# A change to a kernel

A Trainium2 kernel in raw Bass. Each change is traced through the code before it is run; then its result is given, and at the end why.

## The inputs

The reference program's inputs, by name, type and shape:

~~~text
L0_attn_a_x: float32 [16, 512, 256]
L0_attn_a_wq: float32 [256, 256]
L0_attn_a_bq: float32 [256]
L0_attn_a_wk: float32 [256, 256]
L0_attn_a_bk: float32 [256]
L0_attn_a_wv: float32 [256, 256]
L0_attn_a_bv: float32 [256]
L0_attn_a_wo: float32 [256, 256]
L0_attn_a_bo: float32 [256]
L0_attn_b_wq: float32 [256, 256]
L0_attn_b_bq: float32 [256]
L0_attn_b_wk: float32 [256, 256]
L0_attn_b_bk: float32 [256]
L0_attn_b_wv: float32 [256, 256]
L0_attn_b_bv: float32 [256]
L0_attn_b_wo: float32 [256, 256]
L0_attn_b_bo: float32 [256]
L0_attn_b_pw1: float32 [3, 128, 256]
L0_attn_b_pb1: float32 [3, 128]
L0_attn_b_pw2: float32 [3, 16, 128]
L0_attn_b_pb2: float32 [3, 16]
L0_attn_b_sw1: float32 [128, 256]
L0_attn_b_sb1: float32 [128]
L0_attn_b_sw2: float32 [3, 128]
L0_attn_b_sb2: float32 [3]
L0_ffn_Wg: float32 [256, 16]
L0_ffn_w1: float32 [16, 256, 1024]
L0_ffn_w2: float32 [16, 1024, 256]
~~~

## The kernel

This version passes the check below. Parts that the changes do not touch are left out, as marked.

~~~python
from contextlib import ExitStack
import concourse.bass as bass
from concourse import mybir
F32 = mybir.dt.float32
BF16 = mybir.dt.bfloat16
U32 = mybir.dt.uint32
ALU = mybir.AluOpType
ACT = mybir.ActivationFunctionType
AX = mybir.AxisListType
P = 128
BATCH, SEQ, D = 16, 512, 256
HEADS, HD = 16, 16
N_TOK = BATCH * SEQ
TILES = N_TOK // P
DC = D // P
EPS = 1e-5
def wait(eng, sem, value):
    if not isinstance(value, int) or value > 0:
        eng.wait_ge(sem, value)
# ... lines 20 to 58 left out
CH = 8
CHUNKS = TILES // CH
def ln_stats(nc, ch, bn, mean, tmp, done):
    half = lambda i: bn[:, :, i]
    ch.mark(nc.vector.tensor_tensor(mean[:, :], half(1), half(4), ALU.add))
    ch.mark(nc.vector.tensor_tensor(tmp[:, 0, :], half(2), half(5), ALU.add))
    ch.then(nc.vector.tensor_tensor(tmp[:, 1, :], half(1), half(4), ALU.subtract))
    ch.mark(nc.vector.tensor_scalar(mean[:, :], mean[:, :], 0.5, None, ALU.mult))
# ... lines 67 to 69 left out
def split3(nc, ch, rest, part, done):
    for i in range(3):
# ... lines 72 to 74 left out
        else:
            ch.then(copy)
            ch.then(nc.vector.tensor_tensor(rest[:, 1 - i % 2, :], rest[:, i % 2, :], part[:, i, :], ALU.subtract))
# ... lines 78 to 88 left out
BT = SEQ // P
# ... lines 90 to 98 left out
def stage_a(nc, x, wq, bq, wk, bk, wv, bv, wo, bo, tab, wg, tok, rows, out, taken, spare):
# ... lines 100 to 102 left out
    with Stage(nc, "a") as st:
# ... lines 104 to 138 left out
        before = sb("before", [P, P], BF16)
# ... lines 140 to 166 left out
        (w_in, b_in, col_in, tab_in, const, wt_ps, wt_ok, bsplit, bias_in, zeroed, filled,
         var1, sd1, sh1, xs1_ok, xt_ps, xt_ok, k_ps, k_ok, v_ps, v_ok, q_ps, first_ok, row_ok, prod_ok,
         s_ps, e_in, e_out, piece_ok, max_ps, m0_ok, e0_out, part_ok, sum_ps, p_ok,
         pb_ps, pv_dve, pv_act, ctx_ok, c0_ok, o_ps, x1_ok, var2, sd2, sh2, xs2_ok, xt2_ps, xt2_ok,
         lg_ps, ex_in, ex_out, hot_ok, cum_ps, seen_ok, placed, routed, scattered, dch, ach, pch) = [sem(n) for n in (
             "w_in b_in col_in tab_in const wt_ps wt_ok bsplit bias_in zeroed filled "
             "var1 sd1 sh1 xs1_ok xt_ps xt_ok k_ps k_ok v_ps v_ok q_ps first_ok row_ok prod_ok "
             "s_ps e_in e_out piece_ok max_ps m0_ok e0_out part_ok sum_ps p_ok "
             "pb_ps pv_dve pv_act ctx_ok c0_ok o_ps x1_ok var2 sd2 sh2 xs2_ok xt2_ps xt2_ok "
             "lg_ps ex_in ex_out hot_ok cum_ps seen_ok placed routed scattered dve_chain act_chain pool_chain").split()]
# ... lines 177 to 183 left out
        def window(a, lo, dims):
            return bass.AP(tensor=a.tensor, offset=a.offset + lo, ap=[list(a.ap[0])] + dims)
# ... lines 186 to 201 left out
        def _(pool):
            ch = Chain(pool, pch)
# ... lines 204 to 218 left out
            def sums(b, c):
                pool.wait_ge(pv_act, 4 * b + 2 * c + 2)
                wait(pool, o_ps, 2 * b)
# ... lines 222 to 225 left out
            def scatter(b):
                best, rden, idx, place, valid, at, miss = routing(b)
# ... lines 228 to 230 left out
                ch.then(pool.tensor_scalar(at, idx, float(CAP), None, ALU.mult))
                ch.then(pool.tensor_tensor(at, at, place, ALU.add))
                ch.mark(pool.tensor_tensor(pay[:, tile_of(b), GATE], rden, valid, ALU.mult))
                ch.mark(pool.tensor_copy(pay[:, tile_of(b), NUM], num))
                ch.then(pool.tensor_scalar(miss, at, -float(N_TOK), None, ALU.add))
                ch.then(pool.tensor_tensor(miss, miss, num, ALU.subtract))
                ch.then(pool.tensor_tensor(at, miss, valid, ALU.mult))
                ch.then(pool.tensor_scalar(at, at, float(N_TOK), None, ALU.add))
                ch.then(pool.tensor_tensor(at, at, num, ALU.add))
                pool.tensor_copy(slot[:, tile_of(b)], at).then_inc(routed, 1)
# ... lines 241 to 243 left out
                for t in range(BT * b, BT * b + BT):
                    pool.indirect_dma_start(rows[:, :], bass.IndirectOffsetOnAxis(ap=slot[:, t:t + 1], axis=0), pay[:, t, :], None).then_inc(scattered, 16)
# ... lines 246 to 254 left out
        def _(act):
# ... lines 256 to 267 left out
            def normalise1(b):
                act.wait_ge(sh1, b + 1)
                wait(act, xt_ps, b)
                for t in range(BT):
                    last = A(xs1[:, t, :], pay[:, BT * b + t, 0:D], ACT.Identity, scale=ln1[:, 1, t:t + 1], bias=ln1[:, 2, t:t + 1])
                last.then_inc(xs1_ok, 1)
            def turned1(b):
                act.wait_ge(xt_ps, b + 1)
                nc.scalar.copy(xT[:, :, :], p_w[:, :, :]).then_inc(xt_ok, 1)
            def keys(b, c):
                wait(act, prod_ok, 2 * b)
                act.wait_ge(k_ps, 2 * b + DC - c)
                A(kT[:, c, REACH:REACH + SEQ], p_w[:, c, :], ACT.Identity, bias=bcol[:, c:c + 1]).then_inc(k_ok, 1)
            def values(b):
                wait(act, pv_dve, 4 * (b - 1))
                for c in range(DC):
                    act.wait_ge(v_ps, 2 * b + DC - c)
                    A(vT[:, b % 2, c, REACH:REACH + SEQ], p_w[:, c, :], ACT.Identity, bias=bcol[:, DC + c:DC + c + 1],
                      accum_out=vsum[:, b % 2, c:c + 1]).then_inc(v_ok, 1)
            def first_keys(b, c):
                wait(act, s_ps, b)
# ... lines 289 to 291 left out
                A(prod[:, c, OFF, :], p_w[:, c, :], ACT.Copy, scale=kT[:, c, REACH:REACH + 1]).then_inc(first_ok, 1)
            def first_queries(b):
                ch.settle()
                for c in range(DC):
                    last = A(prod[:, c, OFF + 1, :], kT[:, c, REACH:REACH + SEQ], ACT.Copy, scale=q0[:, c:c + 1])
                last.then_inc(row_ok, 1)
            def broad(b, f):
# ... lines 299 to 301 left out
                for s, scale in ((S_FIRST, vT[:, b % 2, c, REACH:REACH + 1]), (S_MEAN, vsum[:, b % 2, c:c + 1])):
                    last = A(by_piece(pv[:, c, s, :])[:, :, u, :], p_b[:, :, s * PT:(s + 1) * PT], ACT.Copy, scale=scale)
# ... lines 304 to 307 left out
            def exponentials0(b):
                act.wait_ge(m0_ok, b + 1)
                A(e0[:, :], s7[:, OFF + 1, :], ACT.Exp, bias=rw[:, 3:4]).then_inc(e0_out, 1)
# ... lines 311 to 313 left out
            def normalise2(b):
                act.wait_ge(sh2, b + 1)
                wait(act, xt2_ps, b)
                for t in range(BT):
                    row = pay[:, BT * b + t, :]
                    last = A(xs2[:, t, :], row[:, 0:D], ACT.Identity, scale=row[:, RSTD:RSTD + 1], bias=shift2[:, t:t + 1])
# ... lines 320 to 328 left out
            for i in range(4):
                act.wait_ge(wt_ps, i + 1)
                A(wT[:, :, i * D:(i + 1) * D], p_b[:, i, :].rearrange("p (c n) -> p c n", c=DC), ACT.Copy, scale=0.25 if i == 0 else 1.0).then_inc(wt_ok, 1)
# ... lines 332 to 373 left out
        def _(dve):
            ch = Chain(dve, dch)
# ... lines 376 to 393 left out
            def products(b, c):
                dve.wait_ge(first_ok, 2 * b + c + 1)
                wait(dve, s_ps, b)
                V.tensor_tensor(prod[:, c, 0:OFF, :], p_w[:, c, :].unsqueeze(1).to_broadcast([P, OFF, SEQ]),
                                window(kT[:, c, :], 0, [[1, OFF], [1, SEQ]]), ALU.mult).then_inc(prod_ok, 1)
            def context(b, f):
# ... lines 400 to 402 left out
                wait(dve, ctx_ok, 2 * (b - 1) + c + 1)
# ... lines 404 to 413 left out
            def scores(b):
# ... lines 415 to 421 left out
                V.tensor_tensor(e6[:, :, :], s7[:, 0:OFF + 1, :], each(den), ALU.subtract).then_inc(e_in, 1)
# ... lines 423 to 457 left out
            def choose(b):
                best, rden, idx, place, valid, at, miss = routing(b)
                dve.wait_ge(lg_ps, b + 1)
                wait(dve, routed, b - 1)
                lg = by_tile(p_o[:, 0:BT * EXPERTS])
                ch.then(V.tensor_reduce(one(best), lg, AX.X, ALU.max))
                V.tensor_tensor(ex[:, :, :], lg, by_tok(best), ALU.subtract).then_inc(ex_in, 1)
# ... lines 465 to 470 left out
            def settle_places(b):
                best, rden, idx, place, valid, at, miss = routing(b)
# ... lines 473 to 535 left out
            ch.then(V.tensor_tensor(spare[:, 0, :, :], spare[:, 0, :, :], spare[:, 1, :, :], ALU.subtract))
        @block.tensor
        def _(pe):
# ... lines 539 to 545 left out
            def turned1(b):
                pe.wait_ge(xs1_ok, b + 1)
                wait(pe, prod_ok, 2 * b)
                turn(xs1, xt_ps)
            def turned2(b):
# ... lines 551 to 555 left out
                else:
                    wait(pe, xt2_ok, b)
                turn(xs2, xt2_ps)
            def project(at, c):
                for d in range(DC):
                    last = mm(p_w[:, c, :], wT[:, d, at + c * P:at + (c + 1) * P], xT[:, d, :], start=d == 0, stop=d == DC - 1)
                return last
            def keys(b, c):
                pe.wait_ge(xt_ok, b + 1)
                wait(pe, xt2_ok, b - 3)
# ... lines 566 to 574 left out
            def scores(b, c):
                if c == 0:
                    pe.wait_ge(row_ok, b + 1)
                    wait(pe, p_ok, b)
# ... lines 579 to 593 left out
            def broad(b, f):
                c, u = phases[f]
                pe.wait_ge(p_ok, b + 1)
                wait(pe, pv_act, 4 * b + f)
                for j in range(JG):
                    at = slice(32 * j, 32 * j + 32)
                    last = mm(p_b[:, j, :], sel_p[at, f * P:(f + 1) * P], pT[at, :, :].rearrange("p o t -> p (o t)"), start=True, stop=True)
                last.then_inc(pb_ps, 1)
            def answers_(b, i):
                if i == 0:
                    pe.wait_ge(c0_ok, b + 1)
                    wait(pe, hot_ok, b - 1)
                wait(pe, x1_ok, 2 * b + i)
# ... lines 607 to 613 left out
            def logits(b):
                pe.wait_ge(xt2_ok, b + 1)
                wait(pe, placed, b)
# ... lines 617 to 684 left out
def attention_tables(np):
    token = np.arange(SEQ)
    bias = lambda diff: (np.exp(np.float32(-0.5) * (diff / np.float32(2.0)) ** 2)
# ... lines 688 to 701 left out
    for o in range(OFF):
        j = i + o - REACH
        band[:, o, :] = np.where((j >= 0) & (j < SEQ), bias(i - j), np.float32(-1e9))
    band[:, OFF, :] = np.where(i > REACH, bias(i), np.float32(-1e9))
    band[:, OFF + 1, :] = bias(i)
    return np.concatenate([a.reshape(P, -1) for a in (sel_s, sel_p, same_head, piece_of, band)], 1).astype(np.float32)
def stage_experts(nc, name, w1, w2, rows, out, taken, spare, skip):
# ... lines 709 to 711 left out
    with Stage(nc, name) as st:
# ... lines 713 to 726 left out
        (const, xq_ok, xet_ps, xet_act, xet_dve, h_ps, h_act, h_dve, y_ps, y_ok, ye_free, go, dch, pch) = [sem(n) for n in (
            "const xq_ok xet_ps xet_act xet_dve h_ps h_act h_dve y_ps y_ok ye_free go dve_chain pool_chain").split()]
        w_in, xe_in, x_out = [[sem(f"{n}{k}") for k in range(2)] for n in ("w_in", "xe_in", "x_out")]
# ... lines 730 to 732 left out
        def _(sp):
            def weights_in(e, par):
                sp.dma_start(w1_s[:, par, :, :].unsqueeze(1), w1_v[bass.ds(e, 1)].rearrange("e p c f -> p e c f")).then_inc(w_in[par], 16)
                sp.dma_start(w2_s[:, par, :, :].unsqueeze(1), w2_v[bass.ds(e, 1)].rearrange("e p j n -> p e j n")).then_inc(w_in[par], 16)
            def tokens_in(e, par):
                sp.dma_start(xe[:, par, :, :].rearrange("p a n -> p (a n)").unsqueeze(1), rows_v[bass.ds(e, 1)].rearrange("e p n -> p e n")).then_inc(xe_in[par], 16)
# ... lines 739 to 742 left out
            with sp.Fori(0, EXPERTS // 2 - 1) as g:
                for par in range(2):
# ... lines 745 to 747 left out
                    sp.wait_ge(x_out[par], 16 * ET * (g + 1))
                    sp.sem_inc(ye_free, 1)
            for par in range(2):
                sp.wait_ge(x_out[par], 16 * ET * EXPERTS // 2)
        @block.gpsimd
        def _(pool):
            ch = Chain(pool, pch)
# ... lines 755 to 757 left out
            def put(e, par):
                for c in range(ET):
                    pool.wait_ge(y_ok, ET * e + c + 1 + YB)
                    pool.sem_inc(go, 1)
                    at = bass.IndirectOffsetOnAxis(ap=dest[:, par, c:c + 1], axis=0)
                    if skip:
                        dma = pool.indirect_dma_start(out[:, :], at, ye[:, par, c, :], None, bounds_check=N_TOK - 1, oob_is_err=False)
                    else:
                        dma = pool.indirect_dma_start(out[:, :], at, ye[:, par, c, :], None)
                    dma.then_inc(x_out[par], 16)
# ... lines 768 to 781 left out
        def _(dve):
            ch = Chain(dve, dch)
# ... lines 784 to 787 left out
            def enter_expert(e, par, half):
                dve.wait_ge(xe_in[par], 16 * half + 16)
                wait(dve, xet_ps, e)
                for c in range(ET):
                    V.tensor_scalar(xq[:, c, :], xe[:, par, c, 0:D], xe[:, par, c, MEAN:MEAN + 1], xe[:, par, c, RSTD:RSTD + 1],
                                    ALU.subtract, ALU.mult).then_inc(xq_ok, 1)
# ... lines 794 to 802 left out
            def answers_(e, par, half):
                dve.wait_ge(ye_free, e + 1)
                ch.then(V.tensor_tensor(place_t[:, :], xe[:, par, :, NUM], flat(taken[:, bass.ds(e, 1), :]), ALU.mult))
                ch.then(V.tensor_tensor(dest[:, par, :], place_t[:, :], flat(spare[:, 0, bass.ds(e, 1), :]), ALU.add))
# ... lines 807 to 827 left out
        def _(pe):
# ... lines 829 to 836 left out
            def hidden(e, par, half):
# ... lines 838 to 840 left out
                for j in range(FC):
                    wait(pe, (h_act, h_dve)[j % 2], FC // 2 * e + j // 2)
# ... lines 843 to 867 left out
def stage_moe(nc, name, x, wg, w1, w2, tok, rows, out, zero_rows, skip):
# ... lines 869 to 873 left out
    with Stage(nc, name) as st:
        sb, ps, sem = st.sb, st.ps, st.sem
        ident = sb("ident", [P, P])
        before = sb("before", [P, P], BF16)
# ... lines 878 to 913 left out
        (const, tab_in, varok, sdok, shift_ok, normed, xt_ps, xt_ok, lg_ps, ex_in, ex_out, hot_ok, cum_ps, seen_ok,
         routed, zeroed, filled, scattered, xq_ok, xet_ps, xet_act, xet_dve, h_ps, h_act, h_dve, y_ps, y_ok, ye_free, go, dch, pch) = [sem(n) for n in (
             "const tab_in varok sdok shift_ok normed xt_ps xt_ok lg_ps ex_in ex_out hot_ok cum_ps seen_ok "
             "routed zeroed filled scattered xq_ok xet_ps xet_act xet_dve h_ps h_act h_dve y_ps y_ok ye_free go dve_chain pool_chain ").split()]
        loaded, w_in, xe_in, x_out = [[sem(f"{n}{k}") for k in range(2)] for n in (
            "loaded", "w_in", "xe_in", "x_out")]
        YB = 2
        block = st.ctx.enter_context(nc.Block())
        chunk = lambda c: bass.ds(c * CT, CT)
        @block.sync
        def _(sp):
# ... lines 925 to 929 left out
            def weights_in(e, par):
                sp.dma_start(w1_s[:, par, :, :].unsqueeze(1), w1_v[bass.ds(e, 1)].rearrange("e p c f -> p e c f")).then_inc(w_in[par], 16)
                sp.dma_start(w2_s[:, par, :, :].unsqueeze(1), w2_v[bass.ds(e, 1)].rearrange("e p j n -> p e j n")).then_inc(w_in[par], 16)
            def tokens_in(e, par):
                sp.dma_start(xe[:, par, :, :].rearrange("p a n -> p (a n)").unsqueeze(1), rows_v[bass.ds(e, 1)].rearrange("e p n -> p e n")).then_inc(xe_in[par], 16)
# ... lines 935 to 947 left out
            with sp.Fori(0, EXPERTS // 2 - 1) as g:
                for par in range(2):
# ... lines 950 to 952 left out
                    sp.wait_ge(x_out[par], 16 * ET * (g + 1))
                    sp.sem_inc(ye_free, 1)
            for par in range(2):
                sp.wait_ge(x_out[par], 16 * ET * EXPERTS // 2)
        @block.gpsimd
        def _(pool):
            ch = Chain(pool, pch)
# ... lines 960 to 971 left out
            for t in range(TILES):
                pool.wait_ge(routed, t // CT + 2)
                pool.indirect_dma_start(rows[:, :], bass.IndirectOffsetOnAxis(ap=slot[:, t:t + 1], axis=0), pay[:, t, :], None).then_inc(scattered, 16)
            pool.wait_ge(filled, 16 * RC)
            def put(e, par):
                for c in range(ET):
                    pool.wait_ge(y_ok, ET * e + c + 1 + YB)
                    pool.sem_inc(go, 1)
                    at = bass.IndirectOffsetOnAxis(ap=dest[:, par, c:c + 1], axis=0)
                    if skip:
                        dma = pool.indirect_dma_start(out[:, :], at, ye[:, par, c, :], None, bounds_check=N_TOK - 1, oob_is_err=False)
                    else:
                        dma = pool.indirect_dma_start(out[:, :], at, ye[:, par, c, :], None)
                    dma.then_inc(x_out[par], 16)
# ... lines 986 to 989 left out
        def _(act):
# ... lines 991 to 997 left out
            def turned(c):
                for h in range(HT):
                    act.wait_ge(xt_ps, HT * c + h + 1)
                    wait(act, lg_ps, HT * c + h - 1)
                    nc.scalar.copy(xT[:, h, :, :], p_x[:, h, :, :]).then_inc(xt_ok, 1)
            def normalise(c, par):
                act.wait_ge(shift_ok, c + 1)
                wait(act, xt_ps, HT * (c - 1))
                for t in range(CT):
                    row = lambda at, n=1: pay[:, bass.ds(c * CT + t, 1), at:at + n].rearrange("p a n -> p (a n)")
                    nc.scalar.activation(xs[:, par, t, :], row(0, D), ACT.Identity, scale=row(RSTD), bias=shift[:, par, t:t + 1]).then_inc(normed, 1)
# ... lines 1009 to 1011 left out
            def enter(c, par):
                deviation(c, par)
                normalise(c, par)
# ... lines 1015 to 1038 left out
        def _(dve):
            ch = Chain(dve, dch)
# ... lines 1041 to 1043 left out
            best, rden, idx, place, valid, at, miss = (route[:, i, :] for i in range(7))
# ... lines 1045 to 1047 left out
            def stats(c, par, half):
                dve.wait_ge(loaded[par], 16 * half + 16)
                for t in range(CT):
                    ch.mark(V.bn_stats(bn[:, t, :], flat(pay[:, bass.ds(c * CT + t, 1), 0:D])))
# ... lines 1052 to 1057 left out
            def choose(c, par):
# ... lines 1059 to 1061 left out
                V.tensor_tensor(ex[:, par, :, :], lg, by_tok(best), ALU.subtract).then_inc(ex_in, 1)
# ... lines 1063 to 1068 left out
            def settle_places(c, par):
# ... lines 1070 to 1078 left out
                num = toks[:, bass.ds(c * CT, CT)]
                ch.mark(V.tensor_scalar(valid, place, float(CAP), None, ALU.is_lt))
                ch.then(V.scalar_tensor_tensor(at, idx, float(CAP), place, ALU.mult, ALU.add))
                ch.mark(V.tensor_tensor(pay[:, chunk(c), GATE], rden, valid, ALU.mult))
                ch.mark(V.tensor_copy(pay[:, chunk(c), NUM], num))
                ch.then(V.scalar_tensor_tensor(miss, at, -float(N_TOK), num, ALU.add, ALU.subtract))
                ch.then(V.tensor_tensor(at, miss, valid, ALU.mult))
                V.scalar_tensor_tensor(slot[:, chunk(c)], at, float(N_TOK), num, ALU.add, ALU.add).then_inc(routed, 1)
# ... lines 1087 to 1116 left out
            ch.then(V.tensor_tensor(spare[:, 0, :, :], spare[:, 0, :, :], spare[:, 1, :, :], ALU.subtract))
            def enter_expert(e, par, half):
                dve.wait_ge(xe_in[par], 16 * half + 16)
                wait(dve, xet_ps, e)
                for c in range(ET):
                    V.tensor_scalar(xq[:, c, :], xe[:, par, c, 0:D], xe[:, par, c, MEAN:MEAN + 1], xe[:, par, c, RSTD:RSTD + 1],
                                    ALU.subtract, ALU.mult).then_inc(xq_ok, 1)
# ... lines 1124 to 1132 left out
            def answers_(e, par, half):
                dve.wait_ge(ye_free, e + 1)
                ch.then(V.tensor_tensor(place_t[:, :], xe[:, par, :, NUM], flat(taken[:, bass.ds(e, 1), :]), ALU.mult))
                ch.then(V.tensor_tensor(dest[:, par, :], place_t[:, :], flat(spare[:, 0, bass.ds(e, 1), :]), ALU.add))
# ... lines 1137 to 1157 left out
        def _(pe):
            mm = nc.tensor.matmul
            pe.wait_ge(const, 3)
            def turned(c, par):
                for h in range(HT):
                    pe.wait_ge(normed, CT * c + (h + 1) * CT // HT)
                    wait(pe, xt_ok, HT * (c - 1) + h + 1)
# ... lines 1165 to 1167 left out
                    last.then_inc(xt_ps, 1)
# ... lines 1169 to 1211 left out
            def hidden(e, par, half):
# ... lines 1213 to 1215 left out
                for j in range(FC):
                    wait(pe, (h_act, h_dve)[j % 2], FC // 2 * e + j // 2)
# ... lines 1218 to 1276 left out
def stage_b(nc, x, wq, bq, wk, bk, wv, bv, wo, bo, pw1, pb1, pw2, pb2, sw1, sb1, sw2, sb2, parts, out):
# ... lines 1278 to 1281 left out
    with Stage(nc, "b") as st:
# ... lines 1283 to 1289 left out
        after = sb("after", [P, P])
# ... lines 1291 to 1297 left out
        xb = sb("xb", [P, BT, D])
        xr = sb("xr", [P, BT, D])
        stg = sb("stg", [P, BT, D])
# ... lines 1301 to 1325 left out
        mean = sb("mean", [P, TILES])
        rstd = sb("rstd", [P, TILES])
        tmp = qf[:, 0, 0:2 * TILES].rearrange("p (a n) -> p a n", a=2)
        f32 = lambda a: a.rearrange("p h n -> p (h n)").bitcast(F32)
        wn = f32(qs[:, 0, :, :])[:, 0:8 * D].rearrange("p (w o n) -> p w o n", w=4, o=DC)
        hn = f32(qs[:, 0, :, :])[:, 8 * D:12 * D].rearrange("p (w n) -> p w n", w=4)
        hT_ = f32(qs[:, 1, :, :])[:, 0:8 * P].rearrange("p (w c n) -> p w c n", w=4, c=DC)
        pool_ = f32(qs[:, 1, :, :])[:, 8 * P:]
        take = lambda lo, n, parts_=P: pool_[0:parts_, lo:lo + n]
        sel = take(0, 31)
        hb = take(32, 4)
        w2n = take(64, P, POL * HEADS)
        s2n = take(192, P, POL)
        w2T = take(320, POL * HEADS + POL)
        xm = take(384, D, BATCH)
        xmT = take(640, DC * BATCH).rearrange("p (c b) -> p c b", c=DC)
        hid = take(680, 4 * BATCH).rearrange("p (w b) -> p w b", w=4)
        b2 = take(760, POL * HEADS + POL, BATCH)
        gl = take(820, POL * HEADS, BATCH).rearrange("p (a h) -> p a h", a=POL)
        pl = take(880, POL, BATCH)
        gs = take(890, 8, BATCH)
        gate = take(900, HEADS, BATCH)
        gch = take(920, D, BATCH)
        gdiag = take(1180, BATCH * HEADS, BATCH).rearrange("p (b h) -> p b h", b=BATCH)
        p_s = ps("p_s", [P, 3, 512])
        p_t = ps("p_t", [P, 3, 512])
        p_p = ps("p_p", [P, 2, 512])
        loaded = [sem(f"loaded{c}") for c in range(XC)]
# ... lines 1354 to 1365 stand in the diff
        H3 = 3 * HEADS
        H2 = 2 * HEADS
        SH = HEADS // 2
        BACK = (p_s[:, 0, :], p_s[:, 1, :], p_s[:, 2, :], p_t[:, 2, :])
        QK = (p_t[:, 0, :], p_t[:, 1, :], p_s[:, 0, :], p_s[:, 1, :])
        SUF = (p_s[:, 2, :], p_t[:, 2, :], p_t[:, 0, :], p_t[:, 1, :])
        def steps(step):
            step(0, 0, proj=True, s=False, t=False, fin=False)
            step(1, 1, proj=True, s=True, t=False, fin=False)
            step(2, 0, proj=True, s=True, t=True, fin=False)
            for k in range(3, BATCH):
                step(k, k % 2)
            step(BATCH, 0, proj=False)
            step(BATCH + 1, 1, proj=False, s=False)
            step(BATCH + 2, 0, proj=False, s=False, t=False)
        @block.sync
        def _(sp):
            for c in range(CHUNKS):
                if c >= XC:
                    sp.wait_ge(mean_used, c - XC + 1)
                sp.dma_start(xc[:, c % XC, :, :], x_v[:, c * CH:(c + 1) * CH, :]).then_inc(loaded[c % XC], 16)
            sp.dma_start(xb[:, :, :], x_v[:, 0:BT, :]).then_inc(xb_in, 16)
            sp.wait_ge(bsplit, 1)
            sp.wait_ge(const, 6)
            for i in range(3):
                sp.dma_start(bias3[i:i + 1, :], bpart[0:1, i, :]).then_inc(bias_in, 16)
            def step(k, par, proj=True, s=True, t=True, fin=True):
                if proj and k < BATCH - 1:
                    sp.wait_ge(staged, BT * (k + 1))
                    sp.dma_start(xb[:, :, :], x_v[:, bass.ds(BT * (k + 1), BT), :]).then_inc(xb_in, 16)
                if t:
                    sp.wait_ge(mt_ok, k - 1)
                    for i in range(3):
                        sp.dma_start(qs[KR + i:KR + i + 1, par, :, :].rearrange("a h (i n) -> a (h i) n", n=P),
                                     mT[i % 2 * 64:i % 2 * 64 + 64, i // 2, :]).then_inc(m_in, 16)
                if fin:
                    sp.dma_start(xr[:, :, :], x_v[:, bass.ds(BT * (k - 3), BT), :]).then_inc(xr_in, 16)
                if proj:
                    sp.wait_ge(q_parts, k + 1)
                    sp.dma_start(w_view[par], qp[:, :, :, :].rearrange("p i j n -> p (i j) n")).then_inc(parts_out, 16)
                if fin:
                    sp.wait_ge(o_ev, BT * (k - 2))
                    sp.dma_start(o_v[:, bass.ds(BT * (k - 3), BT), :], xr[:, :, :]).then_inc(x_out, 16)
                if proj:
                    sp.wait_ge(parts_out, 16 * k + 16)
# ... lines 1411 to 1417 left out
                if fin:
                    sp.wait_ge(x_out, 16 * (k - 2))
                    sp.sem_inc(out_seen, 1)
            sp.wait_ge(free_ok, 1)
            for par in range(2):
                sp.dma_start(ks[KR:KM, par, :, :].rearrange("p h (i n) -> p (h i) n", n=P), ones_b[0:3, :].unsqueeze(1).to_broadcast([3, HEADS * BT, P])).then_inc(ones_in, 16)
            steps(step)
            sp.wait_ge(x_out, 16 * BATCH)
        @block.gpsimd
        def _(pool):
            ch = Chain(pool, pch)
# ... lines 1429 to 1444 left out
            def step(k, par, proj=True, s=True, t=True, fin=True):
                if s:
                    pool.wait_ge(v_ev, BT * k)
                    if t:
                        wait(pool, vg_ok, HG * (k - 2))
                        wait(pool, suf_ps, BT * (k - 2))
                    pool.tensor_tensor(va[:, 1 - par, :, :, 0:HD], vw[:, :, :].rearrange("p t (h c) -> p t h c", c=HD),
                                       bvb[:, :].rearrange("p (h c) -> p h c", c=HD).unsqueeze(1).to_broadcast([P, BT, HEADS, HD]), ALU.add).then_inc(va_ok, 1)
                if proj:
                    pool.wait_ge(qk_hi, k + 1)
                    ch.then(pool.tensor_tensor(flat(qp[:, 1, :, :]), flat(qf[:, :, :]), flat(qp[:, 0, :, :]), ALU.subtract))
                    ch.then(pool.tensor_tensor(flat(qf[:, :, :]), flat(qf[:, :, :]), flat(qp[:, 0, :, :]), ALU.subtract))
                    pool.tensor_tensor(flat(qp[:, 2, :, :]), flat(qf[:, :, :]), flat(qp[:, 1, :, :]), ALU.subtract).then_inc(q_parts, 1)
                if t:
                    for j in range(HG):
                        pool.wait_ge(va_ok, k - 1)
                        pool.wait_ge(pv_ps, HG * (k - 2) + j + 1)
                        pool.tensor_copy(vg[:, :, :, 0:VW], va[:, par, :, bass.ds(GH * j, GH), :]).then_inc(vg_ok, 1)
                    pool.wait_ge(suf_ev, BT * (k - 1))
                    pool.wait_ge(w_exp, k - 1)
                    pool.tensor_tensor(suf[:, :, :, :], suf[:, :, :, :], wm[:, :, :].rearrange("p h i -> p i h").unsqueeze(3).to_broadcast([P, BT, HEADS, VW]), ALU.mult).then_inc(sw_ok, 1)
                if s:
# ... lines 1467 to 1470 left out
                    pool.tensor_tensor(vs[:, 0, :, :], va[:, 1 - par, 1, :, :], vs[:, 1, :, :], ALU.add).then_inc(vs_ok, 1)
            steps(step)
        @block.scalar
        def _(act):
# ... lines 1475 to 1482 left out
            with nc.allow_non_contiguous_dma(reason="a few hundred biases to their partitions"):
                for i, b in enumerate((bq, bk)):
                    act.dma_start(bcol[:, 2 * i:2 * i + 2], b.rearrange("(c p) -> p c", p=P)).then_inc(g_in, 16)
                act.dma_start(hb[:, 0:1], sb1.rearrange("(p a) -> p a", a=1)).then_inc(g_in, 16)
                act.dma_start(hb[:, 1:4], pb1.rearrange("a p -> p a")).then_inc(g_in, 16)
            act.dma_start(b2[:, 0:POL * HEADS], pb2.rearrange("(u a) h -> u (a h)", u=1).to_broadcast([BATCH, POL * HEADS])).then_inc(g_in, 16)
            act.dma_start(b2[:, POL * HEADS:], sb2.rearrange("(u a) -> u a", u=1).to_broadcast([BATCH, POL])).then_inc(g_in, 16)
            for c in range(CHUNKS):
                act.wait_ge(varok, c + 1)
                nc.scalar.activation(rstd[:, c * CH:(c + 1) * CH], tmp[:, 0, c * CH:(c + 1) * CH], ACT.Sqrt).then_inc(sdok, 1)
            for i in range(4):
                act.wait_ge(wt_ps, i + 1)
                nc.scalar.copy(wT[:, :, i * D:(i + 1) * D], (p_s[:, i, :] if i < 3 else p_t[:, 0, :]).rearrange("p (c n) -> p c n", c=DC)).then_inc(wt_ok, 1)
            for i in range(2):
                act.wait_ge(wt_ps, 5 + i)
                nc.scalar.copy(hT_[:, 2 * i:2 * i + 2, :, :], p_t[:, 1 + i, :].rearrange("p (w c n) -> p w c n", w=2, c=DC)).then_inc(wt_ok, 1)
            act.wait_ge(wt_ps, 7)
            nc.scalar.copy(w2T, p_p[:, 0, 0:POL * HEADS + POL]).then_inc(wt_ok, 1)
            act.wait_ge(mlp_ps, 2)
            act.wait_ge(g_in, 112)
            for i in range(4):
                nc.scalar.activation(hid[:, i, :], p_t[:, 0, i * BATCH:(i + 1) * BATCH], ACT.Gelu, bias=hb[:, i:i + 1]).then_inc(gelu, 1)
            act.wait_ge(e_in, 1)
            nc.scalar.activation(gl, gl, ACT.Exp).then_inc(e_out, 1)
# ... lines 1507 to 1512 stand in the diff
                    wait(act, m_in, 48 * (k - 2))
                    nc.scalar.copy(mT[:, :, :], p_p[:, 1, 0:P].bitcast(BF16).rearrange("p (a n) -> p a n", a=2)).then_inc(mt_ok, 1)
# ... lines 1515 to 1520 stand in the diff
                if fin:
                    act.wait_ge(ct_ps, k - 2)
                    nc.scalar.copy(xT[:, :, :], p_s[:, 0:2, :]).then_inc(ct_ok, 1)
                if t:
                    wait(act, back_ev, BT * (k - 2))
                    for i in range(BT):
                        act.wait_ge(suf_ps, BT * (k - 2) + i + 1)
                        nc.scalar.copy(suf[:, i, :, :].rearrange("p h c -> p (h c)"), SUF[i][:, 0:HEADS * VW]).then_inc(suf_ev, 1)
                    act.wait_ge(w_ready, k - 1)
                    nc.scalar.activation(wm[:, :, :], wm[:, :, :], ACT.Exp).then_inc(w_exp, 1)
                if t:
                    for j in range(HG):
                        group = HG * (k - 2) + j
                        for g in range(GH):
                            if g == 0:
                                act.wait_ge(pv_ps, group + 1)
                            for m, (lo, hi) in enumerate(((0, 512), (512, WIDTH))):
                                act.wait_ge(t_ps, 2 * (GH * group + g) + m + 1)
                                nc.scalar.activation(pt[:, g, lo:hi], p_t[:, :, :].rearrange("p a n -> p (a n)")[:, lo:hi], ACT.Exp).then_inc(exp_ev, 1)
            steps(step)
        @block.vector
        def _(dve):
            ch = Chain(dve, dch)
            V = nc.vector
            def stats(c):
                dve.wait_ge(loaded[c % XC], 16 * (c // XC) + 16)
                for t in range(CH):
                    ch.mark(V.bn_stats(bn[:, t, :], xc[:, c % XC, t, :]))
                ch.settle()
                of = slice(c * CH, (c + 1) * CH)
                ln_stats(nc, ch, bn, mean[:, of], tmp[:, :, of], varok)
                dve.wait_ge(varok, c + 1)
            stats(0)
            for c in range(CHUNKS):
                if c + 1 < CHUNKS:
                    stats(c + 1)
                dve.wait_ge(sdok, c + 1)
                of = rstd[:, c * CH:(c + 1) * CH]
                ch.then(V.reciprocal(of, of))
                for t in range(CH):
                    at = c * CH + t
# ... lines 1562 to 1567 stand in the diff
            V.tensor_copy(flat(xmT), p_p[:, 1, 0:DC * BATCH]).then_inc(mlp_ok, 1)
            dve.wait_ge(gate_ps, 1)
            dve.wait_ge(g_in, 112)
            ch.mark(V.tensor_tensor(flat(gl), p_p[0:BATCH, 0, 0:POL * HEADS], b2[:, 0:POL * HEADS], ALU.add))
            ch.then(V.tensor_tensor(pl, p_p[0:BATCH, 0, POL * HEADS:POL * HEADS + POL], b2[:, POL * HEADS:], ALU.add))
            ch.mark(V.tensor_reduce(gs[:, 0:POL].unsqueeze(2), gl, AX.X, ALU.max))
            ch.then(V.tensor_reduce(gs[:, POL:POL + 1], pl, AX.X, ALU.max))
            ch.mark(V.tensor_tensor(gl, gl, gs[:, 0:POL].unsqueeze(2).to_broadcast([BATCH, POL, HEADS]), ALU.subtract))
            V.tensor_scalar(pl, pl, gs[:, POL:POL + 1], None, ALU.subtract).then_inc(e_in, 1)
            dve.wait_ge(e_out, 2)
            ch.mark(V.tensor_reduce(gs[:, 0:POL].unsqueeze(2), gl, AX.X, ALU.add))
            ch.then(V.tensor_reduce(gs[:, POL:POL + 1], pl, AX.X, ALU.add))
            ch.then(V.reciprocal(gs[:, 0:POL + 1], gs[:, 0:POL + 1]))
            ch.then(V.tensor_scalar(pl, pl, gs[:, POL:POL + 1], None, ALU.mult))
            ch.then(V.tensor_tensor(gs[:, 0:POL], gs[:, 0:POL], pl, ALU.mult))
            ch.then(V.tensor_scalar(gate, gl[:, 0, :], gs[:, 0:1], None, ALU.mult))
            for i in range(1, POL):
                ch.then(V.scalar_tensor_tensor(gate, gl[:, i, :], gs[:, i:i + 1], gate, ALU.mult, ALU.add))
            ch.then(V.tensor_scalar(gch.rearrange("p (h c) -> p h c", c=HD), gate.unsqueeze(2).to_broadcast([BATCH, HEADS, HD]), 0.25, None, ALU.mult))
            ch.then(V.tensor_scalar(gate, gate, -1e9, None, ALU.mult))
            V.tensor_tensor(gdiag, ident[0:BATCH, 0:BATCH].unsqueeze(2).to_broadcast([BATCH, BATCH, HEADS]),
                            gate.unsqueeze(1).to_broadcast([BATCH, BATCH, HEADS]), ALU.mult).then_inc(gate_ok, 1)
            dve.wait_ge(gate_ps, 2)
            ch.mark(V.tensor_copy(flat(gq[:, :, :]), p_p[:, 1, 0:DC * BATCH]))
            ch.settle()
# ... lines 1593 to 1595 left out
            def step(k, par, proj=True, s=True, t=True, fin=True):
                if fin:
                    dve.wait_ge(sw_ok, k - 2)
                    for i in range(BT):
                        dve.wait_ge(back_ps, BT * (k - 3) + i + 1)
                        V.tensor_tensor(ob[:, i, :, :], BACK[i].rearrange("p (h c) -> p h c", c=GW)[:, :, 0:VW], suf[:, i, :, :], ALU.add).then_inc(back_ev, 1)
                    dve.wait_ge(back_ev, BT * (k - 2))
                    ch.then(V.reciprocal(rd[:, :, :].unsqueeze(3), ob[:, :, :, HD:VW]))
                    V.tensor_tensor(cx[:, :, :].rearrange("p i (h c) -> p i h c", c=HD), ob[:, :, :, 0:HD],
                                    rd[:, :, :].unsqueeze(3).to_broadcast([P, BT, HEADS, HD]), ALU.mult).then_inc(ctx_ok, 1)
                if proj:
                    wait(dve, q_parts, k)
                    for j in range(4):
                        dve.wait_ge(qk_ps, 4 * k + j + 1)
                        src = QK[j]
                        if j < 2:
                            V.tensor_scalar(qf[:, j, :], src, bcol[:, j:j + 1], gq[:, j, bass.ds(k, 1)], ALU.add, ALU.mult).then_inc(qk_ev, 1)
                        else:
                            V.tensor_scalar(qf[:, j, :], src, bcol[:, j:j + 1], None, ALU.add).then_inc(qk_ev, 1)
                if t:
                    wait(dve, sw_ok, k - 2)
                    V.tensor_tensor(wm[:, :, :], mneg[:, par, :, :], ng[:, bass.ds(k - 2, 1), :].rearrange("p a h -> p h a").to_broadcast([P, HEADS, BT]), ALU.add).then_inc(w_ready, 1)
                if proj:
                    wait(dve, va_ok, k)
                    for i in range(BT):
                        dve.wait_ge(v_ps, BT * k + i + 1)
                        V.tensor_copy(vw[:, i, :], p_p[:, i % 2, 0:D]).then_inc(v_ev, 1)
                if fin:
                    dve.wait_ge(xr_in, 16 * (k - 2))
                    for i in range(BT):
# ... lines 1626 to 1633 stand in the diff
                for j in range(HG):
                    if s:
                        for h in range(GH * j + min(j, 1), min(GH * j + GH + 1, HEADS)):
                            maxima(k, par, h)
                    if t and j < HG - 1:
                        sums_out(j)
                if s:
                    dve.wait_ge(smax, H3 * k + 3)
                    wait(dve, mt_ps, k - 1)
                    m = mneg[:, 1 - par, :, :].rearrange("p h i -> p (h i)")
                    ch.then(V.tensor_copy(mpart[:, 0, :], m))
                    ch.then(V.tensor_tensor(mrest[:, 0, :], m, mpart[:, 0, :], ALU.subtract))
                    ch.then(V.tensor_copy(mpart[:, 1, :], mrest[:, 0, :]))
                    ch.then(V.tensor_tensor(mrest[:, 1, :], mrest[:, 0, :], mpart[:, 1, :], ALU.subtract))
# ... lines 1648 to 1658 stand in the diff
                spot = {3: 0, 2: 512, 0: 896, 1: 1024}
                def red(i, src):
                    n = (i + 1) * P
                    return V.tensor_tensor_reduce(junk[:, h % 2, spot[i]:spot[i] + n], src, mask_s[:, SEQ - n:], -1.0, -MASKED, ALU.add, ALU.min, to(i))
                wait(dve, smax, first)
                dve.wait_ge(s_ps, first + 1)
                red(3, p_s[:, 0, :]).then_inc(smax, 1)
                dve.wait_ge(s_ps, first + 2)
                red(2, p_s[:, 1, 0:384])
# ... lines 1668 to 1674 stand in the diff
            mm = nc.tensor.matmul
            tr = nc.tensor.transpose
            pe.wait_ge(const, 6)
            pe.wait_ge(w_in, 128)
            for i in range(4):
                dst = p_s[:, i, :] if i < 3 else p_t[:, 0, :]
                for c in range(DC):
                    for o in range(DC):
                        last = tr(dst[:, c * D + o * P:c * D + (o + 1) * P], wn[:, i, o, c * P:(c + 1) * P], ident[:, :])
                last.then_inc(wt_ps, 1)
            for i in range(2):
                for w in range(2):
                    for c in range(DC):
                        last = tr(p_t[:, 1 + i, (2 * w + c) * P:(2 * w + c + 1) * P], hn[:, 2 * i + w, c * P:(c + 1) * P], ident[:, :])
                last.then_inc(wt_ps, 1)
            tr(p_p[:, 0, 0:POL * HEADS], w2n, ident[0:POL * HEADS, 0:POL * HEADS])
            tr(p_p[:, 0, POL * HEADS:POL * HEADS + POL], s2n, ident[0:POL, 0:POL]).then_inc(wt_ps, 1)
            for b in range(BATCH):
                pe.wait_ge(normed, BT * (b + 1))
                for i in range(BT):
                    last = mm(p_p[0:BATCH, 1, 0:D], sel[:, 15 - b:31 - b], xc[:, b // 2 % XC, BT * (b % 2) + i, :], start=b + i == 0, stop=b == BATCH - 1 and i == BT - 1)
                if b % 2:
                    last.then_inc(mean_used, 1)
            pe.wait_ge(mean_ok, 1)
            for c in range(DC):
# ... lines 1700 to 1718 left out
            pe.sem_inc(ot_ok, 1)
            def step(k, par, proj=True, s=True, t=True, fin=True):
                half = k // 2
                if t:
                    pe.wait_ge(m_ok, k - 1)
                    pe.wait_ge(v_ev, BT * k if proj else BT * min(k, BATCH))
                    for i in range(2):
                        last = tr(p_p[:, 1, i * P // 2:(i + 1) * P // 2].bitcast(BF16), mpart[:, 2 * i:2 * i + 2, :].rearrange("p a n -> p (a n)"), ident_b[:, :])
                    last.then_inc(mt_ps, 1)
                if s or t:
                    pe.wait_ge(smax, H3 * (k - 1) + 3 if proj else H3 * (min(k, BATCH + 1) - 1) + 3)
                if t or fin:
                    pe.wait_ge(exp_ev, H2 * (k - 2) + 2 if proj else H2 * (min(k, BATCH + 2) - 2) + 2)
                if proj:
                    pe.wait_ge(staged, BT * k + BT)
                    for c in range(DC):
                        for i in range(BT):
                            last = tr(p_t[:, c, i * P:(i + 1) * P], stg[:, i, c * P:(c + 1) * P], ident[:, :])
                    last.then_inc(xt_ps, 1)
                if fin:
                    pe.wait_ge(ot_ok, HG * (k - 2) + 1)
                    for i in range(BT):
                        for j in range(HG):
                            last = tr(BACK[i][:, j * P:(j + 1) * P], oT[:, j, i * P:(i + 1) * P], ident[:, :])
                        last.then_inc(back_ps, 1)
                if proj:
                    pe.wait_ge(xt_ok, k + 1)
                    for j in range(4):
                        if fin and j >= 2:
                            pe.wait_ge(back_ev, BT * (k - 3) + j - 1)
                        for c in range(DC):
                            last = mm(QK[j], wT[:, c, j * P:(j + 1) * P], xT[:, c, :], start=c == 0, stop=c == DC - 1)
# ... lines 1751 to 1756 stand in the diff
                        for c in range(DC):
                            last = mm(p_p[:, i % 2, 0:D], xT[:, c, i * P:(i + 1) * P], wT[:, c, 2 * D:3 * D], start=c == 0, stop=c == DC - 1)
                        last.then_inc(v_ps, 1)
                if fin:
                    pe.wait_ge(ctx_ok, k - 2)
                    if proj:
                        pe.wait_ge(qk_ev, 4 * k + 4)
                    pe.wait_ge(back_ev, BT * (k - 2))
                    for c in range(DC):
                        for i in range(BT):
                            last = tr(p_s[:, c, i * P:(i + 1) * P], cx[:, i, c * P:(c + 1) * P], ident[:, :])
                    last.then_inc(ct_ps, 1)
                if t:
                    pe.wait_ge(vs_ok, k - 1)
                    for i in range(BT):
                        if fin and i < 2:
                            pe.wait_ge(back_ev, BT * (k - 3) + 3 + i)
                        if proj and i >= 2:
                            pe.wait_ge(qk_ev, 4 * k + i - 1)
                        val = lambda j: va[:, par, j, :, :].rearrange("p h c -> p (h c)")
                        dst = SUF[i][:, 0:HEADS * VW]
                        last = mm(dst, after[:, :], val(i), start=True, stop=i == BT - 1)
                        if i < BT - 1:
                            behind = vs[:, i, :, :].rearrange("p h c -> p (h c)") if i < 2 else val(BT - 1)
                            last = mm(dst, ones[:, :], behind, start=False, stop=True)
                        last.then_inc(suf_ps, 1)
                if fin:
                    if proj:
                        pe.wait_ge(v_ev, BT * k + BT)
# ... lines 1786 to 1798 left out
                if t:
                    pe.wait_ge(ones_in, 32)
                    pe.wait_ge(m_in, 48 * (k - 1))
                    wait(pe, suf_ev, BT * (k - 1))
                    if proj:
# ... lines 1804 to 1808 left out
                pe.sem_inc(heads_on, 1)
# ... lines 1810 to 1819 left out
            def scores(k, par, h):
                n = 3 * (HEADS * (k - 1) + h)
                query = lambda i: qs[0:KR, 1 - par, bass.ds(h, 1), i * P:(i + 1) * P].rearrange("p a n -> p (a n)")
                keys = lambda i: ks[0:KR, 1 - par, bass.ds(h, 1), 0:(i + 1) * P].rearrange("p a n -> p (a n)")
# ... lines 1824 to 1829 left out
            def weights(k, par, h):
                n = 2 * (HEADS * (k - 2) + h)
                key = lambda j: ks[0:KM, par, bass.ds(h, 1), j * P:(j + 1) * P].rearrange("p a n -> p (a n)")
                queries = lambda j: qs[0:KM, par, bass.ds(h, 1), j * P:SEQ].rearrange("p a n -> p (a n)")
# ... lines 1834 to 1839 left out
            def sums(k, par, j):
                group = HG * (k - 2) + j
                if j == 0:
                    wait(pe, o_ev, BT * (k - 2))
                    pe.wait_ge(v_ev, BT * min(k + 1, BATCH))
                    pe.wait_ge(mt_ok, k - 1)
                pe.wait_ge(vg_ok, group + 1)
                pe.wait_ge(ot_ok, group + 1)
# ... lines 1848 to 1889 left out
~~~

## The check

Each version is built for the chip and then run in the instruction-level simulator with its race detector on. The run must end, and the outputs must be finite and agree with the reference within bounds. A version can fail by a data race, a semaphore race, a deadlock, NaN or inf, wrong values, a read of memory that it has not written, or a refusal by the build. The simulator fills memory that was never written with NaN and refuses most reads of bytes that still belong to an earlier tile.

## Change 1, to the kernel above

~~~diff
--- before.py
+++ after.py
@@ -1354,12 +1354,12 @@
         names = ("const w_in b_in g_in varok sdok normed wt_ps wt_ok bsplit bias_in mean_ok mlp_ps mlp_ok "
                  "gate_ps gate_ok gelu e_in e_out free_ok staged xt_ps xt_ok qk_ps qk_ev qk_hi q_parts v_ps v_ev va_ok "
                  "suf_ps suf_ev ct_ps ct_ok ctx_ok o_ps o_ev s_ps smax t_ps exp_ev pv_ps m_ok mt_ps mt_ok "
-                 "m_in parts_out xr_in x_out w_ready w_exp ones_in mean_used xb_in back_ps back_ev sw_ok vg_ok ot_ok heads_on out_seen vs_ok dch pch").split()
+                 "m_in parts_out xr_in x_out w_ready w_exp ones_in mean_used xb_in back_ps back_ev sw_ok vg_ok ot_ok heads_on out_seen vs_ok shifts dch pch").split()
         S_ = {n: sem(n) for n in names}
         (const, w_in, b_in, g_in, varok, sdok, normed, wt_ps, wt_ok, bsplit, bias_in, mean_ok, mlp_ps, mlp_ok,
          gate_ps, gate_ok, gelu, e_in, e_out, free_ok, staged, xt_ps, xt_ok, qk_ps, qk_ev, qk_hi, q_parts, v_ps, v_ev, va_ok,
          suf_ps, suf_ev, ct_ps, ct_ok, ctx_ok, o_ps, o_ev, s_ps, smax, t_ps, exp_ev, pv_ps, m_ok, mt_ps, mt_ok,
-         m_in, parts_out, xr_in, x_out, w_ready, w_exp, ones_in, mean_used, xb_in, back_ps, back_ev, sw_ok, vg_ok, ot_ok, heads_on, out_seen, vs_ok, dch, pch) = [S_[n] for n in names]
+         m_in, parts_out, xr_in, x_out, w_ready, w_exp, ones_in, mean_used, xb_in, back_ps, back_ev, sw_ok, vg_ok, ot_ok, heads_on, out_seen, vs_ok, shifts, dch, pch) = [S_[n] for n in names]
         stacked = [[sem(f"stacked{par}_{g}") for g in range(2)] for par in range(2)]
         block = st.ctx.enter_context(nc.Block())
         flat = lambda a: a.rearrange("p a n -> p (a n)")
@@ -1507,6 +1507,14 @@
             nc.scalar.activation(pl, pl, ACT.Exp).then_inc(e_out, 1)
             act.wait_ge(free_ok, 1)
             act.sem_inc(exp_ev, 2)
+            def normalise(k):
+                act.wait_ge(xb_in, 16 * k + 16)
+                wait(act, xt_ps, k)
+                for i in range(BT):
+                    at = BT * k + i
+                    nc.scalar.activation(stg[:, i, :], xb[:, i, :], ACT.Identity, scale=rstd[:, at:at + 1], bias=mean[:, at:at + 1]).then_inc(staged, 1)
+            act.wait_ge(shifts, 1)
+            normalise(0)
             def step(k, par, proj=True, s=True, t=True, fin=True):
                 if t:
                     act.wait_ge(mt_ps, k - 1)
@@ -1515,6 +1523,8 @@
                 if proj:
                     act.wait_ge(xt_ps, k + 1)
                     nc.scalar.copy(xT[:, :, :], p_t[:, 0:2, :]).then_inc(xt_ok, 1)
+                    if k < BATCH - 1:
+                        normalise(k + 1)
                     act.wait_ge(qk_ev, 4 * k + 4)
                     wait(act, parts_out, 16 * k)
                     nc.scalar.copy(flat(qp[:, 0, :, :]), flat(qf[:, :, :])).then_inc(qk_hi, 1)
@@ -1562,6 +1572,7 @@
                     V.tensor_scalar(xc[:, c % XC, t, :], xc[:, c % XC, t, :], mean[:, at:at + 1], rstd[:, at:at + 1], ALU.subtract, ALU.mult).then_inc(normed, 1)
             dve.wait_ge(b_in, 16)
             split3(nc, ch, brow, bpart, bsplit)
+            V.scalar_tensor_tensor(mean[:, :], mean[:, :], -1.0, rstd[:, :], ALU.mult, ALU.mult).then_inc(shifts, 1)
             dve.wait_ge(mean_used, CHUNKS)
             V.tensor_copy(xm, p_p[0:BATCH, 1, 0:D]).then_inc(mean_ok, 1)
             dve.wait_ge(mlp_ps, 1)
@@ -1626,8 +1637,6 @@
                         dve.wait_ge(o_ps, BT * (k - 3) + i + 1)
                         x_t = xr[:, i, :]
                         V.tensor_tensor(x_t, p_p[:, i % 2, 0:D], x_t, ALU.add).then_inc(o_ev, 1)
-                if proj and k < BATCH - 1:
-                    normalise(k + 1)
                 def sums_out(j):
                     dve.wait_ge(pv_ps, HG * (k - 2) + j + 2)
                     V.tensor_copy(flat(oT[:, bass.ds(j, 1), :]), p_p[:, 0, :]).then_inc(ot_ok, 1)
@@ -1648,11 +1657,6 @@
                     V.tensor_copy(mpart[:, 2, :], mrest[:, 1, :]).then_inc(m_ok, 1)
                 if t:
                     sums_out(HG - 1)
-            def normalise(k):
-                dve.wait_ge(xb_in, 16 * k + 16)
-                wait(dve, xt_ps, k)
-                for i in range(BT):
-                    V.tensor_scalar(stg[:, i, :], xb[:, i, :], mean[:, bass.ds(BT * k + i, 1)], rstd[:, bass.ds(BT * k + i, 1)], ALU.subtract, ALU.mult).then_inc(staged, 1)
             def maxima(k, par, h):
                 first = 3 * (HEADS * (k - 1) + h)
                 to = lambda i: mneg[:, 1 - par, bass.ds(h, 1), i]
@@ -1668,7 +1672,6 @@
                 red(0, p_s[:, 1, 384:512]).then_inc(smax, 1)
                 dve.wait_ge(s_ps, first + 3)
                 red(1, p_s[:, 2, 0:256]).then_inc(smax, 1)
-            normalise(0)
             steps(step)
         @block.tensor
         def _(pe):
@@ -1751,6 +1754,7 @@
                         last.then_inc(qk_ps, 1)
                     if t:
                         pe.wait_ge(mt_ok, k - 1)
+                    wait(pe, v_ev, BT * k)
                     for i in range(BT):
                         if i >= 2:
                             pe.wait_ge(v_ev, BT * k + i - 1)
~~~

### Trace

**Step 1. The diff, hunk by hunk.**
- Semaphore lists: `shifts` is inserted before `dch pch` in the string and in the tuple.
- ACT preamble: new `normalise(k)` reads `xb`, `rstd`, `mean`, writes `stg`, increments `staged`. It also adds `act.wait_ge(shifts, 1)` and `normalise(0)`.
- ACT step: `normalise(k + 1)` between the `xT` copy and the `qk_ev` wait.
- DVE preamble: `mean` becomes -mean·rstd in place, incrementing `shifts`.
- DVE step: the `normalise` call, its definition and `normalise(0)` go.
- PE: `wait(pe, v_ev, BT * k)` before the V projections.

**Step 2. Names and operands.**
String and tuple agree in order, so each semaphore keeps its own name. The new DVE line has the form out, in0, scalar, in1, op0, op1, as in `V.scalar_tensor_tensor(miss, at, -float(N_TOK), num, ...)`. All operands are fp32 SBUF [128, 64]. The activation computes func(scale·in + bias) with [128,1] fp32 pointers, legal on ScalarE. `steps` is a Python loop, so `at = BT * k + i` is an integer; the last trip is k=15, i=3, at=63, inside TILES=64. Algebra: x·rstd + (-mean·rstd) equals (x-mean)·rstd, with only an fp32 rounding difference.

**Step 3. Is the in-place `mean` safe?**
Its readers before the overwrite are the DVE `xc` normalisations, all earlier on the same FIFO queue, with `split3` and its settled operations between. The write follows those reads. Is `rstd` complete? The last `reciprocal` is inside `ch.then`, and `mean` was settled by `dve.wait_ge(varok, c + 1)`. Does anyone later want the plain mean? The printed uses are the `xc` loop and the old `normalise`, now gone. ACT reads only after `shifts` reaches 1, which also covers `rstd`. Lines 1593 to 1595 are hidden.

**Step 4. `xb` and `stg`.**
k=0: SP loads `xb`, `xb_in`=16; ACT waits 16 and writes four rows, `staged`=4. SP step 0 waits `staged` 4 and loads batch 1, `xb_in`=32. ACT step 0 waits `xt_ps` 1, copies `xT`, then `normalise(1)` waits 32 and `xt_ps` 1, so PE has read the old `stg`. Middle, k=7: `staged` 32 gates the load, `xb_in` 144 gates ACT, `xt_ps` 8 gates `stg`. Last, k=14: `normalise(15)` gives `staged`=64, which PE needs at step 15. One load is in flight at a time, and `staged` has only ACT increments. These counts match exactly.

**Step 5. Can ACT's earlier block close a cycle?**
ACT step k at `normalise(k+1)` needs SP to reach the top of step k. SP's printed waits in step k-1 are `q_parts` k, `o_ev` BT(k-3), `mt_ok` k-2 and `x_out` 16(k-3). `q_parts` k needs `qk_hi` k, made by ACT in step k-1, already past. `o_ev` comes from DVE and PE work of step k-1, whose ACT inputs (`ct_ok` and before) are also past. PE's `xt_ps` k+1 needs `staged` 4k+4, produced one ACT step earlier. `xt_ok` is incremented before the block, so PE's QK products can go on. At start, `shifts` comes before DVE's gate work and needs nothing from later ACT code. Lines 1411 to 1417 are hidden; no printed edge makes a loop.

**Step 6. What did the old `staged` carry from DVE to PE?**
`staged` 4k+4 used to mean DVE had finished, in step k-1, all `qk_ev`, `v_ev` and `o_ev`. ACT now increments it before `act.wait_ge(qk_ev, ...)`, so it carries none of these. Each PSUM bank needs another edge.

**Step 7. `p_t[:, 0:2]`, the transposes of step k.**
DVE reads QK[0] and QK[1] there in step k-1. At step 1, `staged`=8 can arrive before DVE reads QK[0] of step 0. Does PE overwrite it? PE at step 0 passed `pe.wait_ge(v_ev, BT * k + i - 1)` with i=3, so `v_ev`≥2. DVE issues its four `qk_ev` operations before any `v_ev` one and is strict FIFO, so those reads are over. The same holds at k=7 with `v_ev`≥26 from step 6. The banks' ACT readers, `exp_ev`, are awaited explicitly for t steps, and `suf_ev` by `wait(pe, suf_ev, BT * (k - 1))` before the weights.

**Step 8. `p_p`, the V projections.**
Step 1, i=0 writes `p_p[:, 0]`, which DVE read at i=2 of step 0; i=1 meets the i=3 read. PE knew only `v_ev`≥2. The new wait is `v_ev`≥4 and covers both. From k=2 the top of the t block already waits `v_ev` BT·k, before the mT transposes into `p_p[:, 1]`.
Readers of `p_p[:, 0]` in `sums_out` of step k-1: at k=3 PE waits `ot_ok` HG+1, which counts step 2's groups given the offset of one. At k=2 there were no sums yet. The `o_ev` readers of step k-1 are covered by `wait(pe, o_ev, BT * (k - 2))` in that step's `sums`. ACT's read of `p_p[:, 1]` is covered by `pe.wait_ge(mt_ok, k - 1)`.

**Step 9. `p_s` banks.**
QK[2], QK[3] and BACK write `p_s`. DVE's score reads are covered by `smax` H3(k-1)+3: 51 at k=2, with three increments per head and offset 3. At step 1 only QK reads of step 0 matter, which `v_ev` covers. BACK[3] is `p_t[:, 2]`, with `exp_ev` awaited. No bank is left without an edge.

**Step 10. The first step.**
`staged`=4 once followed the whole DVE preamble, including `V.tensor_copy(flat(gq...), p_p[:, 1, ...])`. Now it follows ACT's `act.wait_ge(free_ok, 1)`. PE writes `p_p[:, 1]` in step 0 at i=1, after `qk_ps` but with no printed `qk_ev` wait. If `free_ok` is raised by DVE after `ch.settle()`, all is ordered. The increment is in no printed line; the places after `settle` (1593 to 1595) and in PE (1700 to 1718) are hidden. This stays open, and nothing printed shows it broken.

**Step 11. What DVE and SP lost.**
DVE no longer waits `xb_in` and `xt_ps`. Its later writes have their own waits: `q_parts` for `qf`, `va_ok` for `vw`, `mt_ps` for `mpart`, `xr_in` for `xr`. SP's stores wait `q_parts` and `o_ev` themselves. ACT's new operations touch only SBUF, so they add no PSUM bank use.

**Step 12. Weighing.**
The riskiest access is PE's V projection into `p_p` at step 1, closed by the added `wait(pe, v_ev, BT * k)`; next is the transpose into `p_t`, closed by the inner `v_ev` waits. The remaining doubt is who raises `free_ok`. The forecast is a pass, with a data race at step 0 as the likeliest alternative.

Verdict before the run: it passes the check (chance of passing: 85 in 100).

### Result

The version passed the check. It also gave the right result on a Trainium2 chip.

## Why change 1 passed

A near version failed with a data race:

~~~text
PsumBankConflict: PSUM bank conflict (core 0): PE WRITE(b_p_p) and the earlier DVE READ(b_p_p) both use PSUM bank 6, partitions 0-31, and nothing orders them: the earlier instruction is DVE instruction #1647 and engine PE is only synchronized with DVE instructions through #1646.
Prior Instruction I-10089 : DVE TensorCopy wait:S[b_v_ps]>=3 out=[dt.float32@b_vw_set+512:[[1024, 128], [1, 256]]] in=[dt.float32@b_p_p_set:[[1024, 128], [1, 256]]]  update:S[b_v_ev]++1
[cut]
~~~

From that version to this one:

~~~diff
--- before.py
+++ after.py
@@ -1755,4 +1755,5 @@
                     if t:
                         pe.wait_ge(mt_ok, k - 1)
+                    wait(pe, v_ev, BT * k)
                     for i in range(BT):
                         if i >= 2:
~~~

The move takes `normalise` from DVE to ACT, so `staged` no longer tells PE that DVE has finished its earlier PSUM reads. The weakest point is step 1. There PE writes `mm(p_p[:, i % 2, 0:D], ...)` with i=0, into the bank that DVE reads at i=2 of step 0. Inside step 0, PE waited only to `pe.wait_ge(v_ev, BT * k + i - 1)` with i=3, which is `v_ev` 2. The block with `pe.wait_ge(v_ev, BT * k if proj else ...)` runs only with t, so it starts at step 2. The added `wait(pe, v_ev, BT * k)` asks for 4 at step 1 and covers both banks.

The near version lacks only that line. Its message names DVE TensorCopy I-10089, waiting `b_v_ps` >= 3 and incrementing `b_v_ev`: the third V copy of step 0, reading `p_p[:, 0]`, bank 6. PE is synchronized one DVE instruction short of it, through #1646. The message does not identify the PE write; the i=0 projection of step 1 is likely.

The deciding rule is in the PSUM page of the Trainium skill and in the message: two engines' accesses to one bank and quadrant must be ordered. In the passing kernel before the change, DVE's `normalise(k + 1)` came after its V copies, so `staged` ordered them.

The trace in hindsight. The forecast was right. Step 8 decided it: it named the i=2 read, PE's knowledge of only `v_ev`≥2, and the new wait for 4, as the near version's message confirms.

Step 5 has a false list: "SP's printed waits in step k-1 are `q_parts` k, `o_ev` BT(k-3), `mt_ok` k-2 and `x_out` 16(k-3)". Two more are printed: `staged` 4k and `parts_out` 16k. ACT has met the first before its step k-1 begins, by `normalise(k-1)`; the second follows SP's own store, so the conclusion stands.

Step 10 left open who raises `free_ok`, in left-out lines; the pass shows the checker found no fault there, without showing the line. Steps 3 and 5 also touched left-out lines, and the pass reports neither wrong values nor a hang.

To carry over. When work that increments a semaphore moves to another engine, list what the old engine had finished before that increment. Then find another wait for each PSUM bank involved, especially in the first steps, where the waits under `if t` or `if fin` do not run.
